# A change to a kernel

A Trainium2 kernel in raw Bass. Each change is traced through the code before it is run; then its result is given, and at the end why.

## The inputs

From the reference program:

~~~python
kernel_name = 'mk_xattn_ffn_d4_seqx_r8_e29c04'
~~~

The reference program's inputs, by name, type and shape:

~~~text
x: float32 [4, 512, 128]
ctx_1024: float32 [4, 77, 128]
mask_1x1xSxS2_fk1: float32 [1, 1, 512, 77]
mask_BxS2_bk1: bool [4, 77]
L0_xattn_Wq: float32 [128, 128]
L0_xattn_bq: float32 [128]
L0_xattn_Wk: float32 [128, 128]
L0_xattn_bk: float32 [128]
L0_xattn_Wv: float32 [128, 128]
L0_xattn_bv: float32 [128]
L0_xattn_Wo: float32 [128, 128]
L0_xattn_bo: float32 [128]
L0_ffn_gate_w: float32 [8, 128]
L0_ffn_w_up: float32 [8, 256, 128]
L0_ffn_w_down: float32 [8, 128, 256]
L0_ffn_expert_bias: float32 [8]
L1_xattn_Wq: float32 [128, 1024]
L1_xattn_Wkv: float32 [128, 2048]
L1_xattn_Wout: float32 [1024, 128]
L1_xattn_bout: float32 [128]
L1_ffn_gate_w: float32 [8, 128]
L1_ffn_gate_b: float32 [8]
L1_ffn_w1: float32 [8, 512, 128]
L1_ffn_b1: float32 [8, 512]
L1_ffn_w2: float32 [8, 128, 512]
L1_ffn_b2: float32 [8, 128]
L2_xattn_Wq: float32 [128, 1024]
L2_xattn_Wkv: float32 [128, 2048]
L2_xattn_Wo: float32 [1024, 128]
L2_xattn_bo: float32 [128]
L2_ffn_w1_w: float32 [512, 128]
L2_ffn_w1_s: float32 [512]
L2_ffn_w2_w: float32 [512, 128]
L2_ffn_w2_s: float32 [512]
L2_ffn_h1_w: float32 [512, 512]
L2_ffn_h1_s: float32 [512]
L2_ffn_h2_w: float32 [512, 512]
L2_ffn_h2_s: float32 [512]
L2_ffn_w3_w: float32 [128, 512]
L2_ffn_w3_s: float32 [128]
L3_xattn_Wq: float32 [128, 512]
L3_xattn_Wk: float32 [128, 512]
L3_xattn_Wv: float32 [128, 512]
L3_xattn_Wo: float32 [512, 128]
L3_xattn_bo: float32 [128]
L3_ffn_centroids: float32 [8, 128]
L3_ffn_w1: float32 [8, 128, 512]
L3_ffn_b1: float32 [8, 512]
L3_ffn_w2: float32 [8, 512, 128]
L3_ffn_b2: float32 [8, 128]
L3_ffn_gamma: float32 [8, 128]
L3_ffn_beta: float32 [8, 128]
~~~

## The kernel

This version passes the check below. Parts that the changes do not touch are left out, as marked.

~~~python
from contextlib import ExitStack
import numpy as np
import concourse.bass as bass
from concourse import mybir
F32 = mybir.dt.float32
F32R = mybir.dt.float32r
I32 = mybir.dt.int32
U32 = mybir.dt.uint32
U8 = mybir.dt.uint8
ALU = mybir.AluOpType
ACT = mybir.ActivationFunctionType
ET = mybir.EngineType
AX = mybir.AxisListType.X
P = 128
NT = 16
KEYS = 77
NB = 4
BK = NB * KEYS
NE = 8
EROWS = 2048 + P
SPARE = NE * EROWS
EPS = 1e-5
ROW = P + 4
VC = P + 16
TOK, FIRST, W0, W1 = P, P + 1, P + 2, P + 3
DUMP = 2 * 2048
YROWS = DUMP + 8 * P
HEADS = (16, 16, 16, 8)
ROUTED = (0, 1, 3)
TOPK = {0: 2, 1: 1, 3: 1}
HID = {0: 256, 1: 512, 3: 512}
BLOCKS = {0: 39, 1: 23, 3: 23}
GATE = {0: 0, 1: 1, 3: 2}
GROUPS = ([(0, 6), (6, 12), (12, 16)], [(0, 6), (6, 12), (12, 16)], [(0, 6), (6, 12), (12, 16)], [(0, 6), (6, 8)])
ON_DVE = (0, 6, 16, 6)
def spans(L):
    nt = -(-HEADS[L] * KEYS // P)
    return [list(range(0, 3)), *(list(range(q, min(q + 4, nt))) for q in range(3, nt, 4))]
def needs(L, q):
    last = min(P * spans(L)[q][-1] + P, HEADS[L] * KEYS) - 1
    return next(k for k, (_, h1) in enumerate(GROUPS[L]) if last < h1 * KEYS)
def part_of(L, part):
    return [0] if part == 0 else range(1, len(GROUPS[L]))
class Signal:
    def __init__(self, ctx, nc, name, events):
        self.sem = ctx.enter_context(nc.semaphore(name))
        self.value = {e: n + 1 for n, e in enumerate(events)}
        self.n = 0
    def at(self, *event):
        return self.sem, self.value[event]
    def up(self, *event):
        self.n += 1
        assert self.value[event] == self.n, (event, self.n)
        return self.sem
class Own:
    def __init__(self, ctx, nc, name):
        self.sem = ctx.enter_context(nc.semaphore(name))
        self.n = 0
    def at(self, n):
        return self.sem, n
    def up(self):
        self.n += 1
        return self.sem
class Transfers:
    def __init__(self, ctx, nc, name, events, ring):
        events = list(events)
        self.sems = [ctx.enter_context(nc.semaphore(f"{name}{k}")) for k in range(ring)]
        self.nth = {e: n for n, e in enumerate(events)}
        self.total = len(events)
    def at(self, *event):
        n = self.nth[event]
        return self.sems[n % len(self.sems)], 16 * (n // len(self.sems) + 1)
    def up(self, *event):
        return self.sems[self.nth[event] % len(self.sems)]
    def before(self, *event):
        n = self.nth[event]
        return self.sems[n % len(self.sems)], 16 * (n // len(self.sems))
    def ends(self):
        for k, s in enumerate(self.sems):
            n = len(range(k, self.total, len(self.sems)))
            if n:
                yield s, 16 * n
class Engine:
    def __init__(self, e):
        self.e, self.known = e, {}
    def wait_ge(self, sem, value):
        if value > self.known.get(id(sem), 0):
            self.known[id(sem)] = value
            self.e.wait_ge(sem, value)
def make_plan():
    plan = []
    sides = {}
    def put(*piece):
        plan.append(piece)
    def side(name, pieces):
        sides.setdefault(name, []).extend(pieces)
    def tick(n=1):
        for _ in range(n):
            for q in sides.values():
                if q and isinstance(q[0], int):
                    q[0] -= 1
                    if not q[0]:
                        q.pop(0)
                elif q:
                    plan.append(q.pop(0))
    def drain(*names):
        while any(sides.get(n) for n in (names or list(sides))):
            for n in names or list(sides):
                while sides.get(n) and isinstance(sides[n][0], int):
                    sides[n].pop(0)
                if sides.get(n):
                    plan.append(sides[n].pop(0))
    def norm_rows(u, L, g, near=(3, 9)):
        return [("ln", u, L, g, 0), ("ln", u, L, g, 1), ("ln", u, L, g, 2), near[0], ("ln", u, L, g, 3),
                ("ln", u, L, g, 4), ("ln", u, L, g, 5), ("ln", u, L, g, 6), ("ln", u, L, g, 7), near[1]]
    def backs(L, g):
        return [("back", L, g, c) for c in range(TOPK[L])]
    def combs(L, g):
        return [("comb", L, g, c) for c in range(TOPK[L])]
    def before(L, g):
        out = []
        if L in (1, 2):
            out += backs(L - 1, g) if g == 0 else [*backs(L - 1, g), 12]
            out += combs(L - 1, g)
        out += [*norm_rows("q", L, g), ("xt", "q", L, g)]
        if L == 0:
            out += [6, ("wq", g)]
        return out + ([("load", f"L{L + 1}k")] if g == 3 and L < 3 else [])
# ... lines 129 to 145 left out
    def keyside(L, v):
        out = []
        nh = HEADS[L]
        for q in range(nh // 8 + 1):
            if q < nh // 8:
                out.append(("prod", L, v, q))
            if q:
                out += [("fold", L, v, h) for h in range(8 * q - 8, 8 * q)]
        if v == 0:
            out += [("vwt", L, n, q) for n in range(NB) for q in range(len(spans(L)))]
        return out
    def live(s, *pieces):
        return [(*w[:-1], s - w[-1]) for w in pieces if 0 <= s - w[-1] < NT]
# ... lines 159 to 236 left out
        def until(*piece):
            if piece in rest:
                for p in rest[:rest.index(piece) + 1]:
                    put(*p)
                del rest[:rest.index(piece) + 1]
        def now(*pieces):
            for p in pieces:
                put(*p)
# ... lines 245 to 296 left out
    def woven(a, b):
        a, b = ([p for p in q if not isinstance(p, int)] for q in (a, b))
        n = 0
        for k, piece in enumerate(a):
            put(*piece)
            while n < len(b) * (k + 1) // len(a):
                put(*b[n])
                n += 1
        for piece in b[n:]:
            put(*piece)
    def values_and_rows(L):
        side_work = keyside(L, 0)
        vwt = [p for p in side_work if p[0] == "vwt"]
        norm = [p for p in norm_rows("q", L, 0) if not isinstance(p, int)]
        for piece in [*backs(L - 1, 0), *(p for p in side_work if p[0] != "vwt"), *combs(L - 1, 0), *norm[:2],
                      *vwt[:3], *norm[2:], *vwt[3:6], ("xt", "q", L, 0), *vwt[6:]]:
            put(*piece)
    def experts(L):
        nbk = BLOCKS[L]
        put("first", L)
        for s in range(nbk + 3):
            if s + 4 < nbk:
                put("block", L, s + 4)
            for d, what in enumerate(("X", "U", "H", "D")):
                if 0 <= s - d < nbk:
                    put(what, L, s - d)
# ... lines 323 to 328 left out
    def values(n):
        out = [("a0", n), 5] if n else []
        out += [("vbd", n), 6]
        for q in range(len(spans(0))):
            out += [("vw0", n, q), 3]
        return out
# ... lines 335 to 367 left out
    for piece in keyside(3, 0):
# ... lines 369 to 378 left out
def program(nc, D, O):
    with ExitStack() as ctx:
        body(nc, ctx, D, O)
def body(nc, ctx, D, O):
    plan = make_plan()
    def events(kind, *last):
        for k, *at in plan:
            if k == kind and (not last or at[-1] in last):
                yield tuple(at[:-1]) if last else tuple(at)
    def signal(name, *of):
        return Signal(ctx, nc, name, of[0] if len(of) == 1 and not isinstance(of[0], str) else events(*of))
    def ring(kinds, banks):
        turn = [p for p in plan if p[0] in kinds]
        return {p: banks[n % len(banks)] for n, p in enumerate(turn)}
    bank = [ctx.enter_context(nc.psum_tensor(f"bank{i}", [P, 512], F32))[:, :] for i in range(8)]
    nth_s = [p for p in plan if p[0] == "S"]
    bank_s = {p: n % (3 if p[1] == 0 else 4) for n, p in enumerate(nth_s)}
    bank_t = ring(("xt", "wq", "T", "Ot"), (4, 5))
    bank_k = ring(("k0", "v0", "fold", "vwt"), (0, 1, 2, 3))
    bank_x, bank_u, bank_h, bank_d = (ring((n,), b) for n, b in
                                      (("X", (6, 7)), ("U", (0, 1)), ("H", (2, 3)), ("D", (4, 5))))
    bank_f = ring(("mid",), (0, 1))
    bank_y = ring(("down",), (6, 7))
    OUT, MISC, SIDE = 6, 7, 3
    top = [-(-nc.sbuf_base // 64) * 64]
    def put(name, shape, dt=F32, at=None):
        n = int(np.prod(shape[1:])) * (1 if dt == U8 else 4)
        o = top[0] if at is None else at
        if at is None:
            top[0] += -(-n // 32) * 32
        t = nc.alloc_sbuf_tensor_at("s_" + name, shape, dt, offset=o)
        return t[tuple(slice(None) for _ in shape)]
# ... lines 411 to 430 left out
    gamT = put("gamT", [P, 8])
    betT = put("betT", [P, 8])
# ... lines 433 to 445 left out
    OH = put("OH", [P, 2, NT, 8])
    POS = put("POS", [P, NT, 8])
# ... lines 448 to 458 left out
    je = put("je", [P, 40], I32)
# ... lines 460 to 479 left out
    GM = put("GM", [P, 4, 512])
    VWf = put("VW", [P, NB * 10 * VC])
    VW = VWf[:, 0:NB * 10 * P].rearrange("p (n t c) -> p n t c", n=NB, c=P)
    VV = VWf.rearrange("p (n t c) -> p n t c", n=NB, c=VC)
    A = put("A", [P, NB, 16 * KEYS])
    at_s = top[0]
    S = [put(f"S{i}", [P, 16 * KEYS]) for i in range(3)]
    PT = [put(f"PT{i}", [P, 10, P]) for i in range(2)]
    xe = [put(f"xe{i}", [P, ROW]) for i in range(6)]
    xeT = [put(f"xeT{i}", [P, P]) for i in range(2)]
    yo = [put(f"yo{i}", [P, P]) for i in range(6)]
    Vbd = [put(f"Vbd{i}", [P, 16 * KEYS], at=at_m + 64 * KEYS * i) for i in range(2)]
    VWT = put("VWT", [P, NB, 16 * KEYS], at=at_s)
    hs, hT = ([put(f"h{n}{i}", [P, 512], at=at_s + 4096 * m + 2048 * i) for i in range(2)]
              for m, n in enumerate("sT"))
    at_f = at_k + 4 * 4 * 512
    fh, fl = ([put(f"f{n}{i}", [P, 4, 512], F32R, at=at_f + 16384 * i + 8192 * m) for i in range(3)]
              for m, n in enumerate("hl"))
    ff = [[put(f"ff{i}{m}", [P, 4, 512], at=at_f + 16384 * i + 8192 * m) for m in range(2)] for i in range(3)]
    ft = [put(f"ft{i}", [P, 512], at=at_f + 49152 + 2048 * i) for i in range(2)]
    f32t = [put(f"f32t{i}", [P, 512], at=at_f + 49152 + 4096 + 2048 * i) for i in range(4)]
    ob, oT = ([yb[k][:, i, :] for i in (0, 1)] for k in (0, 1))
    hh = put("hh", [P, 4096], F32R, at=at_m)
    hl = put("hl", [P, 4096], F32R, at=at_m + 16384)
    xf = [put(f"xf{i}", [P, 4, P], at=at_k + 2048 * i) for i in range(4)]
    up_w = {0: arena[:, 0:2048], 1: moe1, 3: moe1}
    down_w = {0: arena[:, 2048:4096], 1: moe2, 3: moe2}
    O1, O2, O5 = 0, 512, 5120
    xs, ys = {}, {}
    for L in ROUTED:
        xs[L] = nc.dram_tensor(f"xs_L{L}", [SPARE + P, ROW], F32, kind="Internal").ap()
        ys[L] = nc.dram_tensor(f"ys_L{L}", [YROWS, P], F32, kind="Internal").ap()
    def flat(ap):
        return ap.rearrange("p a b -> p (a b)")
    def rep(ap, n, at):
        v = ap.unsqueeze(at)
        shape = list(v.shape)
        shape[at] = n
        return v.broadcast_to(shape)
    def whole(t):
        return t[tuple(slice(None) for _ in t.shape)]
    LOADS = {
# ... lines 522 to 539 left out
    for L in (1, 2, 3):
# ... lines 541 to 543 left out
    load_sem = {name: ctx.enter_context(nc.semaphore("load_" + name)) for name in LOADS}
    def loaded(name):
        return load_sem[name], 16 * len(LOADS[name])
    def by_act(L, v):
        return v == 1 and L < 3
    def even_left(L, v, q):
        return prod_odd.at(L, v, q) if by_act(L, v) else prod_even.at(L, v, q)
    def on_dve_vwt(L, n, q):
        return (n * len(spans(L)) + q) % 2 == 1 if L == 3 else n == NB - 1
    k0_sum, v0_sum, vw0_sum = signal("k0_sum", "k0"), signal("v0_sum", "v0"), signal("vw0_sum", "vw0")
    prod_sum, fold_sum, vwt_sum = (signal(n + "_sum", n) for n in ("prod", "fold", "vwt"))
    xt_sum, wq_sum = signal("xt_sum", "xt"), signal("wq_sum", "wq")
    scores, turned, att_sum = signal("scores", "S"), signal("turned", "T"), signal("att_sum", "O")
    o_turned, wo_sum = signal("o_turned", "Ot"), signal("wo_sum", "Wo")
    gates, counted, tallied = signal("gates", "route", 0), signal("counted", "route", 9), signal("tallied", "sched", 0)
    x_sum, u_sum, h_sum, d_sum = (signal(n + "_sum", n) for n in ("X", "U", "H", "D"))
    gate_sum = signal("gate_sum", ((g, o, n) for k, *a in plan if k == "up" for g, o in [a] for n in (1, 2)))
    mid_sum, down_sum = signal("mid_sum", "mid"), signal("down_sum", "down")
    masks = signal("masks", "init")
    k0_key, a0_made = signal("k0_key", "k0"), signal("a0_made", "a0")
    prod_even = signal("prod_even", (a for a in events("prod") if not by_act(*a[:2])))
    fold_dve = signal("fold_dve", (a for a in events("fold") if a[1] == 0 and a[2] % 2 == 0))
# ... lines 566 to 576 left out
    tails = signal("tails", "sched", 2)
    block_row, block_expert = signal("block_row", "sched", 5), signal("block_expert", "sched", 6)
    cleared = signal("cleared", "sched", 7)
    tok_made = signal("tok_made", "tok")
    weighed = signal("weighed", "weigh", 2)
    tags = signal("tags", "X")
    x_back, u_back = signal("x_back", "X"), signal("u_back", (a for a in events("U") if a[0] != 0))
    y_made = signal("y_made", "D")
    comb = signal("comb", "comb")
    split_lo = signal("split_lo", "split")
    gated, low = signal("gated", "up"), signal("low", ((k, *a) for k, *a in plan if k == "up" or k == "mid" and a[0] == 0))
    scaled = signal("scaled", "down")
    ot_made = signal("ot_made", "Ot")
# ... lines 590 to 593 left out
    deviation = signal("deviation", "ln", 2)
    xhat = signal("xhat", (a[:3] for a in events("ln") if a[0] == "x" and a[3] == 7))
    xt_made, wq_made = signal("xt_made", "xt"), signal("wq_made", "wq")
    probs, pt_made = signal("probs", "E"), signal("pt_made", "T")
    sig_exp = signal("sig_exp", "sigm")
    hs_made, ht_made = signal("hs_made", (a for a in events("U") if a[0] == 0)), signal("ht_made", "H")
    split_hi = signal("split_hi", "split")
    gate_act = signal("gate_act", "up")
    high = signal("high", ((k, *a) for k, *a in plan if k == "up" or k == "mid" and a[0] == 0))
    mid_act = signal("mid_act", "mid")
    alpha_exp = signal("alpha_exp", (a[:2] for a in events("weigh") if a[0] == 3 and a[2] == 0))
    tok_sum = signal("tok_sum", "tok")
    filled, vbd_made = signal("filled", "init"), signal("vbd_made", "vbd")
# ... lines 607 to 618 left out
    for kind in ("xt", "S", "back", "X", "wq"):
        for n, at in enumerate(a for a in events(kind) if kind != "S" or a[2] == 0):
            use[kind, at] = n
    for n, at in enumerate(a for a in events("xt") if a[0] == "q"):
        use["xTq", at] = n
    for n, at in enumerate(a for a in events("xt") if a[0] == "r"):
# ... lines 625 to 627 left out
    use.update({("gate", a): n for n, a in enumerate(r_of)})
    tile = [(L, i) for L in range(4) for i in range(NT)]
    nth = {t: n for n, t in enumerate(tile)}
    y_of = list(events("back"))
    blocks = [(L, j) for L in ROUTED for j in range(BLOCKS[L])]
    block_n = {b: n for n, b in enumerate(blocks)}
    def xTq_of(L, g):
        return xTq[use["xTq", ("q", L, g)] % 2]
    def xTr_of(L, g):
        return xf[g] if L == 2 else xTr[use["gate", ("r", L, g)] % 2]
    def x_before(L, i):
        if L == 0:
            return loaded(f"x{i // 4}")
        if L == 3:
            return x_ffn.at(i)
        return comb.at(L - 1, i // 4, TOPK[L - 1] - 1)
    def key_ready(L, n):
        return a0_made.at(n) if L == 0 else fold_act.at(L, 1, HEADS[L] - 1)
    def s_left(L, i, k):
        if L in (0, 2):
            return moved.at(L, i, k)
        if GROUPS[L][k][0] < ON_DVE[L]:
            return shifted.at(L, i, k)
        return probs.at(L, i, k)
    def vwt_left(L, n, q):
        return vwt_dve.at(L, n, q) if on_dve_vwt(L, n, q) else vwt_act.at(L, n, q)
    def fold_left(L, v, h):
        return fold_act.at(L, v, h) if v == 1 or h % 2 else fold_dve.at(L, v, h)
    def value_ready(L, n):
        if L == 0:
            return [vw0_made.at(n, len(spans(0)) - 1)]
        nq = len(spans(L))
        return [vwt_left(L, n, q) for q in range(nq)]
    def tensor_program():
        pe = Engine(nc.tensor)
        empty = {}
        mm, turn = nc.tensor.matmul, nc.tensor.transpose
        expert = {}
        def free(b):
            if b in empty:
                pe.wait_ge(*empty[b])
        def expert_of(L, j):
            pe.wait_ge(*block_expert.at(L))
            expert[j] = nc.values_load(je[0:1, j:j + 1], engines=[ET.PE], min_val=0, max_val=NE - 1,
                                       skip_runtime_bounds_check_because="by construction")
        for piece in plan:
            kind, *at = piece
            if kind == "k0":
                b = bank_k[piece]
                pe.wait_ge(*loaded("k0"))
                mm(bank[b][:, 0:BK], wk[:, 0:P], ctxT, start=True, stop=True).then_inc(k0_sum.up(), 1)
                empty[b] = k0_key.at()
            elif kind == "v0":
                b = bank_k[piece]
                pe.wait_ge(*loaded("v0"))
                mm(bank[b][:, 0:BK], wv[:, 0:P], ctxT, start=True, stop=True).then_inc(v0_sum.up(), 1)
                empty[b] = v0_val.at()
            elif kind == "vw0":
# ... lines 686 to 792 left out
            elif kind == "Wo":
                i, = at
                pe.wait_ge(*ot_made.at(i))
                pe.wait_ge(*loaded("v0"))
                free(SIDE)
                mm(bank[SIDE][:, 0:P], oT[i % 2], wo[:, 0, :], start=True, stop=True).then_inc(wo_sum.up(i), 1)
                empty[SIDE] = x_att.at(0, i)
            elif kind == "route":
                L, g, st = at
                if st == 0:
                    pe.wait_ge(*xt_made.at("r", L, g))
                    pe.wait_ge(*loaded("const"))
                    free(MISC)
                    for t in range(4):
# ... lines 807 to 810 left out
                elif st == 9:
# ... lines 812 to 815 left out
                    mm(bank[MISC][:, 192:224], tri, asg, start=True, stop=False)
                    mm(bank[MISC][:, 192:224], ones, flat(Eb), start=False, stop=True).then_inc(counted.up(L, g), 1)
                    empty[MISC] = placed.at(L, g)
            elif kind == "tok":
                pe.wait_ge(*loaded("const"))
                pe.wait_ge(*filled.at())
                free(MISC)
                mm(bank[MISC][:, 0:1], tri, ones[:, 0:1], start=True, stop=True).then_inc(tok_sum.up(), 1)
                empty[MISC] = tok_made.at()
            elif kind == "sched":
                L, st = at
                if st == 0:
                    pe.wait_ge(*assigned.at(L, 3))
                    free(OUT)
                    mm(bank[OUT][:, 0:8], ones, Sg, start=True, stop=True).then_inc(tallied.up(L), 1)
                    empty[OUT] = tails.at(L)
            elif kind == "X":
                L, j = at
                b, n = bank_x[piece], block_n[L, j]
                pe.wait_ge(*block_in.at(L, j))
                free(b)
                turn(bank[b][:, 0:P], xe[n % 6][:, 0:P], ident).then_inc(x_sum.up(L, j), 1)
                empty[b] = x_back.at(L, j)
            elif kind == "U":
                L, j = at
                b, q, hid = bank_u[piece], j % 2, HID[L]
                expert_of(L, j)
                pe.wait_ge(*loaded(f"L{L}w"))
                pe.wait_ge(*x_back.at(L, j))
                free(b)
                mm(bank[b][:, 0:hid], xeT[q], up_w[L][:, bass.ds(expert[j] * hid, hid)],
                   start=True, stop=True).then_inc(u_sum.up(L, j), 1)
                empty[b] = (hs_made if L == 0 else u_back).at(L, j)
            elif kind == "H":
                L, j = at
                b, q = bank_h[piece], j % 2
                pe.wait_ge(*(hs_made if L == 0 else u_back).at(L, j))
                free(b)
                for t in range(HID[L] // P):
                    w = turn(bank[b][:, P * t:P * t + P], hs[q][:, P * t:P * t + P], ident)
                w.then_inc(h_sum.up(L, j), 1)
                empty[b] = ht_made.at(L, j)
            elif kind == "D":
                L, j = at
                b, q, hid = bank_d[piece], j % 2, HID[L]
                pe.wait_ge(*ht_made.at(L, j))
                free(b)
                for t in range(hid // P):
                    w = mm(bank[b][:, 0:P], hT[q][:, P * t:P * t + P], down_w[L][:, bass.ds(expert[j] * hid + P * t, P)],
                           start=t == 0, stop=t == hid // P - 1)
                w.then_inc(d_sum.up(L, j), 1)
                empty[b] = y_made.at(L, j)
            elif kind == "up":
                g, o = at
                pe.wait_ge(*xt_made.at("r", 2, g))
                pe.wait_ge(*loaded("L2w"))
                for n, off, b in ((1, O1, 2), (2, O2, 3)):
                    free(b)
                    mm(bank[b], arena[:, off + P * o:off + P * o + P], flat(xf[g]), start=True,
                       stop=True).then_inc(gate_sum.up(g, o, n), 1)
                    empty[b] = gate_act.at(g, o) if n == 1 else gated.at(g, o)
            elif kind == "mid":
# ... lines 878 to 901 left out
    def ffn_place(h, g):
        first = {0: (0, 1, 2), 1: (2, 0, 2), 2: (1, 2, 0), 3: (0, 1, 0)}
        return first[g][h]
    def ffn_free(h, g):
        return {(0, 2): mid_sum.at(1, 0, 3), (0, 3): mid_sum.at(1, 1, 3),
                (1, 1): mid_sum.at(0, 0, 3), (1, 2): down_sum.at(7), (1, 3): mid_sum.at(0, 2, 3),
                (2, 0): mid_sum.at(0, 1, 3), (2, 1): mid_sum.at(0, 1, 3),
                (2, 2): mid_sum.at(0, 3, 3), (2, 3): mid_sum.at(0, 3, 3)}.get((h, g))
    def vector_program():
# ... lines 911 to 913 left out
        after = {}
        def again():
            dve.wait_ge(*own.at(own.n))
        for piece in plan:
# ... lines 918 to 1196 left out
            elif kind == "sched":
# ... lines 1198 to 1219 left out
                elif st == 4:
                    again()
                    v.tensor_tensor(a, rep(ij, 8, 2), rep(first, nbk, 1), ALU.is_ge)
                    v.tensor_tensor(c, rep(ij, 8, 2), rep(cum, nbk, 1), ALU.is_lt)
                    v.tensor_scalar(tlf, first, -128.0, float(-SPARE), ALU.mult, ALU.add).then_inc(own.up(), 1)
                    again()
                    v.tensor_tensor(d, a, c, ALU.mult)
# ... lines 1227 to 1240 left out
                elif st == 6:
                    again()
                    v.tensor_copy(je[:, 0:nbk], jf[0][:, 0:nbk]).then_inc(block_expert.up(L), 1)
                else:
                    dve.wait_ge(*tallied.at(L))
                    dve.wait_ge(*placed.at(L, 3))
                    v.memset(Sg, 0.0).then_inc(cleared.up(L), 1)
            elif kind == "X":
                L, j = at
                n, b = block_n[L, j], bank_x[piece]
                dve.wait_ge(*x_sum.at(L, j))
                if j >= 2:
                    dve.wait_ge(*u_sum.at(L, j - 2))
                if L == 3:
                    after["expert", j] = expert_on_dve(dve, L, j)
                    dve.wait_ge(*loaded("const"))
                    e = after["expert", j]
                    v.tensor_scalar(xeT[j % 2], bank[b][:, 0:P], gamT[:, bass.ds(e, 1)], betT[:, bass.ds(e, 1)],
                                    ALU.mult, ALU.add).then_inc(x_back.up(L, j), 1)
                else:
                    v.tensor_copy(xeT[j % 2], bank[b][:, 0:P]).then_inc(x_back.up(L, j), 1)
                row, k = xe[n % 6], n % 8
                dve.wait_ge(*block_in.at(L, j))
                if n >= 8:
                    dve.wait_ge(*returned.at(*blocks[n - 8]))
                if L == 0:
                    v.tensor_scalar(sel[j % 2], row[:, FIRST:FIRST + 1], jf[0][:, j:j + 1], 2048.0, ALU.not_equal,
                                    ALU.mult).then_inc(own.up(), 1)
# ... lines 1269 to 1272 left out
                elif L == 1:
                    v.tensor_scalar(yi[k], row[:, TOK:TOK + 1], dump[:, k:k + 1], None,
                                    ALU.min).then_inc(tags.up(L, j), 1)
                else:
                    v.tensor_scalar(yi[k], row[:, TOK:TOK + 1], dump[:, k:k + 1], None, ALU.min)
                    v.tensor_copy(yw[k], row[:, W0:W0 + 1]).then_inc(tags.up(L, j), 1)
            elif kind == "U":
                L, j = at
                if L != 0:
                    dve.wait_ge(*u_sum.at(L, j))
                    if j >= 2:
                        dve.wait_ge(*h_sum.at(L, j - 2))
                    v.tensor_copy(hs[j % 2], bank[bank_u[piece]]).then_inc(u_back.up(L, j), 1)
            elif kind == "D":
                L, j = at
                dve.wait_ge(*d_sum.at(L, j))
                if j >= 6:
                    dve.wait_ge(*returned.at(L, j - 6))
                src = bank[bank_d[piece]][:, 0:P]
                k = block_n[L, j] % 8
                dve.wait_ge(*tags.at(L, j))
                if L == 0:
                    v.tensor_scalar(yo[j % 6], src, yw[k], None, ALU.mult).then_inc(y_made.up(L, j), 1)
                else:
                    e = after["expert", j] if L == 3 else expert_on_dve(dve, L, j)
                    dve.wait_ge(*loaded("L1b" if L == 1 else "L3b"))
                    w = v.tensor_tensor(yo[j % 6], src, b2bc[:, bass.ds(e * P, P)], ALU.add)
                    if L == 3:
                        w.then_inc(own.up(), 1)
                        again()
                        w = v.tensor_scalar(yo[j % 6], yo[j % 6], yw[k], None, ALU.mult)
# ... lines 1304 to 1349 left out
    ffn_part = [p for p in plan if p[0] == "up" or p[0] == "mid" and p[1] == 0]
    ffn_n = {p: n for n, p in enumerate(ffn_part)}
    def expert_on_dve(dve, L, j):
        dve.wait_ge(*block_expert.at(L))
        return nc.values_load(je[0:1, j:j + 1], engines=[ET.DVE], min_val=0, max_val=NE - 1,
                              skip_runtime_bounds_check_because="by construction")
    def gm_free(L, v):
        before = [a for a in events("fold")]
        at = before.index((L, v, 0))
        return fold_sum.at(*before[at - 1]) if at else vw0_sum.at(NB - 1, len(spans(0)) - 1)
    def att_sum_before(L):
        return att_sum.at(L - 1, NT - 1)
    def vwt_room(L):
        out = [turned.at(L - 1, NT - 1, len(spans(L - 1)) - 1), att_sum.at(L - 1, NT - 1)]
        if L - 1 in ROUTED:
            out.append(d_sum.at(L - 1, BLOCKS[L - 1] - 1))
        return out
    def s_room(L, i):
        out = []
        if (L, i) in nth and nth[L, i] >= 3:
            a, b = tile[nth[L, i] - 3]
            out.append(turned.at(a, b, len(spans(a)) - 1))
        if i < 3 and L:
            out.append(vwt_sum.at(L, NB - 1, len(spans(L)) - 1))
        return out
    def vw_parts(L, n, q, b):
        cols = HEADS[L] * KEYS
        ts = spans(L)[q]
        t0 = ts[0]
        full = [t for t in ts if P * t + P <= cols]
        if full:
            yield flat(VW[:, n, full[0]:full[-1] + 1, :]), b[:, P * (full[0] - t0):P * (full[-1] - t0) + P]
        for t in ts:
            if t not in full:
                m = cols - P * t
                yield VW[0:m, n, t, :], b[0:m, P * (t - t0):P * (t - t0) + P]
    def value_parts(n, q):
        ts, b = spans(0)[q], bank[MISC]
        full = [t for t in ts if P * t + P <= 16 * KEYS]
        yield (VV[:, n, full[0]:full[-1] + 1, 0:P],
               b[:, 0:P * len(full)].rearrange("p (t c) -> p t c", c=P))
        for t in ts[len(full):]:
            m = 16 * KEYS - P * t
            yield VV[0:m, n, t, 0:P], b[0:m, P * (t - ts[0]):P * (t - ts[0]) + P]
    def scalar_program():
        act = Engine(nc.scalar)
        a = nc.scalar.activation
        own = Own(ctx, nc, "own_act")
        nc.scalar.preload_act_table_set("natural_log_exp_and_others")
        for piece in plan:
            kind, *at = piece
            if kind == "load" and at[0] in ("hmask", "x1", "x3", "ident"):
                for dst, src in LOADS[at[0]]:
                    nc.scalar.dma_start(dst, src).then_inc(load_sem[at[0]], 16)
            elif kind == "v0":
                act.wait_ge(*v0_sum.at())
                act.wait_ge(*loaded("k0"))
                a(GM[:, 1, 0:BK], bank[bank_k[piece]][:, 0:BK], ACT.Identity,
                  bias=bcol[:, 2:3]).then_inc(v0_val.up(), 1)
            elif kind == "vw0":
                n, q = at
# ... lines 1411 to 1422 left out
            elif kind == "fold":
                L, v, h = at
                if v == 1 or h % 2:
                    act.wait_ge(*fold_sum.at(L, v, h))
                    if v == 1:
                        act.wait_ge(*scores.at(L - 1, NT - 1, len(GROUPS[L - 1]) - 1))
                    else:
                        for token in vwt_room(L):
                            act.wait_ge(*token)
                    a((VWT, A)[v][:, :, h * KEYS:(h + 1) * KEYS],
                      bank[bank_k[piece]][:, 0:BK].rearrange("p (n k) -> p n k", k=KEYS), ACT.Copy,
                      scale=(1.0, float(64 ** -0.5))[v]).then_inc(fold_act.up(L, v, h), 1)
            elif kind == "vwt":
                L, n, q = at
# ... lines 1437 to 1442 left out
            elif kind == "ln":
                u, L, g, st = at
                if st == 2:
                    act.wait_ge(*variance.at(u, L, g))
                    a(nv[u][1], nv[u][0], ACT.Ln).then_inc(own.up(), 1)
                    act.wait_ge(*own.at(own.n))
                    a(nv[u][2], nv[u][1], ACT.Exp, scale=-0.5).then_inc(deviation.up(u, L, g), 1)
                elif st == 7 and u == "x":
                    act.wait_ge(*scale_made.at(u, L, g))
# ... lines 1452 to 1484 left out
            elif kind == "E":
# ... lines 1486 to 1491 left out
                else:
                    act.wait_ge(*peaks.at(L, i, k))
                    for token in s_room(L, i):
                        act.wait_ge(*token)
                    src = S[s][:, c0:c1] if L == 0 else bank[bank_s["S", L, i, k]][:, 0:c1 - c0]
                    for h in range(h0, h1):
# ... lines 1498 to 1511 left out
            elif kind == "T":
                L, i, q = at
                k, C, b = nth[L, i] % 2, HEADS[L] * KEYS, bank[bank_t[piece]]
                act.wait_ge(*turned.at(L, i, q))
                if nth[L, i] >= 2:
                    act.wait_ge(*att_sum.at(*tile[nth[L, i] - 2]))
                if i < 2 and L:
                    act.wait_ge(*vwt_sum.at(L, NB - 1, len(spans(L)) - 1))
                t0 = spans(L)[q][0]
                full = [t for t in spans(L)[q] if P * t + P <= C]
# ... lines 1522 to 1529 left out
            elif kind == "sigm":
                L, g = at
                act.wait_ge(*gates.at(L, g))
                a(ra[0], bank[MISC][:, 128:160].rearrange("p (t e) -> p t e", e=8), ACT.Exp,
                  scale=-1.0).then_inc(sig_exp.up(L, g), 1)
            elif kind == "tail":
                L, e = at
                if e % 2:
                    zero_tail(act, nc.scalar, ET.Activation, L, e)
            elif kind == "U":
                L, j = at
                if L == 0:
                    act.wait_ge(*u_sum.at(L, j))
                    if j >= 2:
                        act.wait_ge(*h_sum.at(L, j - 2))
                    a(hs[j % 2][:, 0:256], bank[bank_u[piece]][:, 0:256], ACT.Relu).then_inc(hs_made.up(L, j), 1)
            elif kind == "H":
                L, j = at
                b, q = bank[bank_h[piece]], j % 2
                if L != 0:
                    act.wait_ge(*block_expert.at(L))
                    e = nc.values_load(je[0:1, j:j + 1], engines=[ET.Activation], min_val=0, max_val=NE - 1,
                                       skip_runtime_bounds_check_because="by construction")
                    act.wait_ge(*loaded("L1b" if L == 1 else "L3b"))
                act.wait_ge(*h_sum.at(L, j))
                if j >= 2:
                    act.wait_ge(*d_sum.at(L, j - 2))
                if L == 0:
                    w = a(hT[q][:, 0:256], b[:, 0:256], ACT.Square)
                else:
                    for t in range(4):
                        w = a(hT[q][:, P * t:P * t + P], b[:, P * t:P * t + P], ACT.Relu,
                              bias=b1T[:, bass.ds(e * 4 + t, 1)])
                w.then_inc(ht_made.up(L, j), 1)
            elif kind == "split":
                n, = at
                act.wait_ge(*loaded("L2w"))
                act.wait_ge(*d_sum.at(1, BLOCKS[1] - 1))
                a(hh[:, 512 * n:512 * n + 512], arena[:, 1024 + 512 * n:1536 + 512 * n],
                  ACT.Copy).then_inc(split_hi.up(n), 1)
            elif kind == "up":
                g, o = at
                n, place = ffn_n["up", g, o], ffn_place(0, g)
                act.wait_ge(*gate_sum.at(g, o, 1))
                act.wait_ge(*loaded("const"))
                act.wait_ge(*x_att.at(2, NT - 1))
                if ffn_n["up", g, o] and o >= 2:
                    act.wait_ge(*gated.at(g, o - 2))
                a(ft[o % 2], bank[2], ACT.Silu, scale=scol[:, 0, o:o + 1]).then_inc(gate_act.up(g, o), 1)
                act.wait_ge(*gated.at(g, o))
                if ffn_free(0, g):
                    act.wait_ge(*ffn_free(0, g))
                a(fh[place][:, o, :], f32t[n % 4], ACT.Copy).then_inc(high.up("up", g, o), 1)
            elif kind == "mid":
# ... lines 1584 to 1586 left out
                if h == 0:
                    n, place = ffn_n["mid", h, g, o], ffn_place(1, g)
                    act.wait_ge(*low.at(*ffn_part[n - 4]))
                    a(f32t[n % 4], b, ACT.Gelu, scale=scol[:, 2, o:o + 1]).then_inc(mid_act.up(h, g, o), 1)
                    act.wait_ge(*mid_act.at(h, g, o))
                    if ffn_free(1, g):
                        act.wait_ge(*ffn_free(1, g))
                    a(fh[place][:, o, :], f32t[n % 4], ACT.Copy).then_inc(high.up("mid", h, g, o), 1)
                else:
                    if ffn_free(2, g):
                        act.wait_ge(*ffn_free(2, g))
                    a(ff[ffn_place(2, g)][g % 2][:, o, :], b, ACT.Gelu,
                      scale=scol[:, 3, o:o + 1]).then_inc(mid_act.up(h, g, o), 1)
            elif kind == "tables":
                nc.scalar.preload_act_table_set("natural_log_exp_and_others")
            elif kind == "weigh":
                L, g, st = at
                if L == 3 and st == 0:
                    act.wait_ge(*assigned.at(3, g))
                    a(ysf[:, 0, :], wgt[:, 0, 4 * g:4 * g + 4], ACT.Exp, scale=-1.0).then_inc(alpha_exp.up(3, g), 1)
    def q_room(L, g):
        n = use["xTq", ("q", L, g)]
        a, b = q_of[n - 2][1:]
        return scores.at(a, 4 * b + 3, len(GROUPS[a]) - 1)
    def zero_tail(engine, e, et, L, k):
        engine.wait_ge(*tails.at(L))
        engine.wait_ge(*tok_made.at())
        v = nc.values_load(tl[0:1, k:k + 1], engines=[et], min_val=k * EROWS, max_val=k * EROWS + 2048,
                           skip_runtime_bounds_check_because="a count is at most 2048")
        if ROUTED.index(L):
            engine.wait_ge(*tail_zero.before(L, k))
        e.dma_start(xs[L][bass.ds(v, P), :], zero).then_inc(tail_zero.up(L, k), 16)
# ... lines 1619 to 1621 left out
        for piece in plan:
# ... lines 1623 to 1689 left out
    def sync_program():
# ... lines 1691 to 1693 left out
        def first_row(L, j):
            row[j] = nc.values_load(jr[0:1, j:j + 1], engines=[ET.SP], min_val=0, max_val=SPARE,
                                    skip_runtime_bounds_check_because="by construction")
        def block(L, j):
            n = block_n[L, j]
            if block_in.before(L, j)[1]:
                sp.wait_ge(*block_in.before(L, j))
            if n >= 6:
                sp.wait_ge(*x_sum.at(*blocks[n - 6]))
                sp.wait_ge(*tags.at(*blocks[n - 6]))
            q.dma_start(xe[n % 6], xs[L][bass.ds(row[j], P), :]).then_inc(block_in.up(L, j), 16)
        for piece in plan:
# ... lines 1706 to 1736 left out
            elif kind == "first":
                L, = at
# ... lines 1739 to 1776 left out
def kernel(**inputs):
# ... lines 1778 to 1781 left out
    I = {k: _np.asarray(v) for k, v in inputs.items()}
    def cols(w):
        k, n = w.shape
        return w.reshape(k // 128, 128, n).transpose(1, 0, 2)
    def flat(w):
        return w.reshape(w.shape[0], -1)
    def wide(v):
        return _np.broadcast_to(v.reshape(1, -1), (128, v.size))
    f4 = _np.float32
    A = {}
# ... lines 1792 to 1807 left out
    for L, o in (("L1", "Wout"), ("L2", "Wo")):
# ... lines 1809 to 1834 left out
    arrays, D = {}, {}
    for name, a in A.items():
        a = _np.ascontiguousarray(a)
        arrays["in_" + name] = a
        D[name] = nc.dram_tensor("in_" + name, a.shape, _mybir.dt.from_np(a.dtype), kind="ExternalInput").ap()
    out = nc.dram_tensor("out_0", (128, 16, 128), _mybir.dt.float32, kind="ExternalOutput").ap()
# ... lines 1841 to 1845 left out
~~~

## The check

Each version is built for the chip and then run in the instruction-level simulator with its race detector on. The run must end, and the outputs must be finite and agree with the reference within bounds. A version can fail by a data race, a semaphore race, a deadlock, NaN or inf, wrong values, a read of memory that it has not written, or a refusal by the build. The simulator fills memory that was never written with NaN and refuses most reads of bytes that still belong to an earlier tile.

## Change 1, to the kernel above

~~~diff
--- before.py
+++ after.py
@@ -395,8 +395,8 @@
     bank_s = {p: n % (3 if p[1] == 0 else 4) for n, p in enumerate(nth_s)}
     bank_t = ring(("xt", "wq", "T", "Ot"), (4, 5))
     bank_k = ring(("k0", "v0", "fold", "vwt"), (0, 1, 2, 3))
-    bank_x, bank_u, bank_h, bank_d = (ring((n,), b) for n, b in
-                                      (("X", (6, 7)), ("U", (0, 1)), ("H", (2, 3)), ("D", (4, 5))))
+    bank_x, bank_h, bank_d = (ring((n,), b) for n, b in (("X", (6, 7)), ("H", (2, 3)), ("D", (4, 5))))
+    bank_u = {p: p[2] % (2 if p[1] == 0 else 4) for p in plan if p[0] == "U"}
     bank_f = ring(("mid",), (0, 1))
     bank_y = ring(("down",), (6, 7))
     OUT, MISC, SIDE = 6, 7, 3
@@ -499,6 +499,7 @@
     ft = [put(f"ft{i}", [P, 512], at=at_f + 49152 + 2048 * i) for i in range(2)]
     f32t = [put(f"f32t{i}", [P, 512], at=at_f + 49152 + 4096 + 2048 * i) for i in range(4)]
     ob, oT = ([yb[k][:, i, :] for i in (0, 1)] for k in (0, 1))
+    wu = [hs[0], hs[1], put("wu2", [P, 512], at=at_s + 8192)]
     hh = put("hh", [P, 4096], F32R, at=at_m)
     hl = put("hl", [P, 4096], F32R, at=at_m + 16384)
     xf = [put(f"xf{i}", [P, 4, P], at=at_k + 2048 * i) for i in range(4)]
@@ -556,7 +557,8 @@
     scores, turned, att_sum = signal("scores", "S"), signal("turned", "T"), signal("att_sum", "O")
     o_turned, wo_sum = signal("o_turned", "Ot"), signal("wo_sum", "Wo")
     gates, counted, tallied = signal("gates", "route", 0), signal("counted", "route", 9), signal("tallied", "sched", 0)
-    x_sum, u_sum, h_sum, d_sum = (signal(n + "_sum", n) for n in ("X", "U", "H", "D"))
+    x_sum, u_sum, d_sum = (signal(n + "_sum", n) for n in ("X", "U", "D"))
+    h_sum = signal("h_sum", (a for a in events("H") if a[0] == 0))
     gate_sum = signal("gate_sum", ((g, o, n) for k, *a in plan if k == "up" for g, o in [a] for n in (1, 2)))
     mid_sum, down_sum = signal("mid_sum", "mid"), signal("down_sum", "down")
     masks = signal("masks", "init")
@@ -580,7 +582,8 @@
     tok_made = signal("tok_made", "tok")
     weighed = signal("weighed", "weigh", 2)
     tags = signal("tags", "X")
-    x_back, u_back = signal("x_back", "X"), signal("u_back", (a for a in events("U") if a[0] != 0))
+    x_back = signal("x_back", (a for a in events("X") if a[0] != 3))
+    up_made = signal("up_made", (a for a in events("X") if a[0] != 0))
     y_made = signal("y_made", "D")
     comb = signal("comb", "comb")
     split_lo = signal("split_lo", "split")
@@ -597,6 +600,7 @@
     probs, pt_made = signal("probs", "E"), signal("pt_made", "T")
     sig_exp = signal("sig_exp", "sigm")
     hs_made, ht_made = signal("hs_made", (a for a in events("U") if a[0] == 0)), signal("ht_made", "H")
+    x_scaled = signal("x_scaled", (a for a in events("X") if a[0] == 3))
     split_hi = signal("split_hi", "split")
     gate_act = signal("gate_act", "up")
     high = signal("high", ((k, *a) for k, *a in plan if k == "up" or k == "mid" and a[0] == 0))
@@ -631,6 +635,8 @@
     y_of = list(events("back"))
     blocks = [(L, j) for L in ROUTED for j in range(BLOCKS[L])]
     block_n = {b: n for n, b in enumerate(blocks)}
+    def x_turned(L, j):
+        return (x_scaled if L == 3 else x_back).at(L, j)
     def xTq_of(L, g):
         return xTq[use["xTq", ("q", L, g)] % 2]
     def xTr_of(L, g):
@@ -835,21 +841,29 @@
                 pe.wait_ge(*block_in.at(L, j))
                 free(b)
                 turn(bank[b][:, 0:P], xe[n % 6][:, 0:P], ident).then_inc(x_sum.up(L, j), 1)
-                empty[b] = x_back.at(L, j)
+                empty[b] = x_turned(L, j)
             elif kind == "U":
                 L, j = at
                 b, q, hid = bank_u[piece], j % 2, HID[L]
                 expert_of(L, j)
-                pe.wait_ge(*loaded(f"L{L}w"))
-                pe.wait_ge(*x_back.at(L, j))
+                pe.wait_ge(*x_turned(L, j))
                 free(b)
-                mm(bank[b][:, 0:hid], xeT[q], up_w[L][:, bass.ds(expert[j] * hid, hid)],
-                   start=True, stop=True).then_inc(u_sum.up(L, j), 1)
-                empty[b] = (hs_made if L == 0 else u_back).at(L, j)
-            elif kind == "H":
+                if L == 0:
+                    pe.wait_ge(*loaded("L0w"))
+                    mm(bank[b][:, 0:hid], xeT[q], up_w[L][:, bass.ds(expert[j] * hid, hid)],
+                       start=True, stop=True).then_inc(u_sum.up(L, j), 1)
+                    empty[b] = hs_made.at(L, j)
+                else:
+                    pe.wait_ge(*up_made.at(L, j))
+                    for t in range(4):
+                        w = mm(bank[b][:, P * t:P * t + P], wu[j % 3][:, P * t:P * t + P], xeT[q],
+                               start=True, stop=True)
+                    w.then_inc(u_sum.up(L, j), 1)
+                    empty[b] = ht_made.at(L, j)
+            elif kind == "H" and at[0] == 0:
                 L, j = at
                 b, q = bank_h[piece], j % 2
-                pe.wait_ge(*(hs_made if L == 0 else u_back).at(L, j))
+                pe.wait_ge(*hs_made.at(L, j))
                 free(b)
                 for t in range(HID[L] // P):
                     w = turn(bank[b][:, P * t:P * t + P], hs[q][:, P * t:P * t + P], ident)
@@ -859,6 +873,8 @@
                 L, j = at
                 b, q, hid = bank_d[piece], j % 2, HID[L]
                 pe.wait_ge(*ht_made.at(L, j))
+                if L != 0:
+                    pe.wait_ge(*loaded(f"L{L}w"))
                 free(b)
                 for t in range(hid // P):
                     w = mm(bank[b][:, 0:P], hT[q][:, P * t:P * t + P], down_w[L][:, bass.ds(expert[j] * hid + P * t, P)],
@@ -1245,20 +1261,20 @@
                     dve.wait_ge(*tallied.at(L))
                     dve.wait_ge(*placed.at(L, 3))
                     v.memset(Sg, 0.0).then_inc(cleared.up(L), 1)
+            elif kind == "first" and at[0] != 0:
+                L, = at
+                dve.wait_ge(*turned.at(L, NT - 1, len(spans(L)) - 1))
+                after["expert", 0] = up_weights(dve, L, 0)
             elif kind == "X":
                 L, j = at
                 n, b = block_n[L, j], bank_x[piece]
-                dve.wait_ge(*x_sum.at(L, j))
-                if j >= 2:
-                    dve.wait_ge(*u_sum.at(L, j - 2))
-                if L == 3:
-                    after["expert", j] = expert_on_dve(dve, L, j)
-                    dve.wait_ge(*loaded("const"))
-                    e = after["expert", j]
-                    v.tensor_scalar(xeT[j % 2], bank[b][:, 0:P], gamT[:, bass.ds(e, 1)], betT[:, bass.ds(e, 1)],
-                                    ALU.mult, ALU.add).then_inc(x_back.up(L, j), 1)
-                else:
+                if L != 3:
+                    dve.wait_ge(*x_sum.at(L, j))
+                    if j >= 2:
+                        dve.wait_ge(*u_sum.at(L, j - 2))
                     v.tensor_copy(xeT[j % 2], bank[b][:, 0:P]).then_inc(x_back.up(L, j), 1)
+                if L != 0 and j + 1 < BLOCKS[L]:
+                    after["expert", j + 1] = up_weights(dve, L, j + 1)
                 row, k = xe[n % 6], n % 8
                 dve.wait_ge(*block_in.at(L, j))
                 if n >= 8:
@@ -1276,13 +1292,6 @@
                 else:
                     v.tensor_scalar(yi[k], row[:, TOK:TOK + 1], dump[:, k:k + 1], None, ALU.min)
                     v.tensor_copy(yw[k], row[:, W0:W0 + 1]).then_inc(tags.up(L, j), 1)
-            elif kind == "U":
-                L, j = at
-                if L != 0:
-                    dve.wait_ge(*u_sum.at(L, j))
-                    if j >= 2:
-                        dve.wait_ge(*h_sum.at(L, j - 2))
-                    v.tensor_copy(hs[j % 2], bank[bank_u[piece]]).then_inc(u_back.up(L, j), 1)
             elif kind == "D":
                 L, j = at
                 dve.wait_ge(*d_sum.at(L, j))
@@ -1294,7 +1303,7 @@
                 if L == 0:
                     v.tensor_scalar(yo[j % 6], src, yw[k], None, ALU.mult).then_inc(y_made.up(L, j), 1)
                 else:
-                    e = after["expert", j] if L == 3 else expert_on_dve(dve, L, j)
+                    e = after["expert", j]
                     dve.wait_ge(*loaded("L1b" if L == 1 else "L3b"))
                     w = v.tensor_tensor(yo[j % 6], src, b2bc[:, bass.ds(e * P, P)], ALU.add)
                     if L == 3:
@@ -1353,6 +1362,13 @@
         dve.wait_ge(*block_expert.at(L))
         return nc.values_load(je[0:1, j:j + 1], engines=[ET.DVE], min_val=0, max_val=NE - 1,
                               skip_runtime_bounds_check_because="by construction")
+    def up_weights(dve, L, j):
+        e = expert_on_dve(dve, L, j)
+        dve.wait_ge(*loaded(f"L{L}w"))
+        if j >= 3:
+            dve.wait_ge(*u_sum.at(L, j - 3))
+        nc.vector.tensor_copy(wu[j % 3], up_w[L][:, bass.ds(e * 512, 512)]).then_inc(up_made.up(L, j), 1)
+        return e
     def gm_free(L, v):
         before = [a for a in events("fold")]
         at = before.index((L, v, 0))
@@ -1395,6 +1411,11 @@
         act = Engine(nc.scalar)
         a = nc.scalar.activation
         own = Own(ctx, nc, "own_act")
+        expert = {}
+        def expert_on_act(L, j):
+            act.wait_ge(*block_expert.at(L))
+            return nc.values_load(je[0:1, j:j + 1], engines=[ET.Activation], min_val=0, max_val=NE - 1,
+                                  skip_runtime_bounds_check_because="by construction")
         nc.scalar.preload_act_table_set("natural_log_exp_and_others")
         for piece in plan:
             kind, *at = piece
@@ -1536,6 +1557,15 @@
                 L, e = at
                 if e % 2:
                     zero_tail(act, nc.scalar, ET.Activation, L, e)
+            elif kind == "X" and at[0] == 3:
+                L, j = at
+                expert[j] = expert_on_act(L, j)
+                act.wait_ge(*loaded("const"))
+                act.wait_ge(*x_sum.at(L, j))
+                if j >= 2:
+                    act.wait_ge(*u_sum.at(L, j - 2))
+                a(xeT[j % 2], bank[bank_x[piece]][:, 0:P], ACT.Identity, bias=betT[:, bass.ds(expert[j], 1)],
+                  scale=gamT[:, bass.ds(expert[j], 1)]).then_inc(x_scaled.up(L, j), 1)
             elif kind == "U":
                 L, j = at
                 if L == 0:
@@ -1545,13 +1575,11 @@
                     a(hs[j % 2][:, 0:256], bank[bank_u[piece]][:, 0:256], ACT.Relu).then_inc(hs_made.up(L, j), 1)
             elif kind == "H":
                 L, j = at
-                b, q = bank[bank_h[piece]], j % 2
+                b, q = bank[bank_h[piece] if L == 0 else bank_u["U", L, j]], j % 2
                 if L != 0:
-                    act.wait_ge(*block_expert.at(L))
-                    e = nc.values_load(je[0:1, j:j + 1], engines=[ET.Activation], min_val=0, max_val=NE - 1,
-                                       skip_runtime_bounds_check_because="by construction")
+                    e = expert[j] if L == 3 else expert_on_act(L, j)
                     act.wait_ge(*loaded("L1b" if L == 1 else "L3b"))
-                act.wait_ge(*h_sum.at(L, j))
+                act.wait_ge(*(h_sum if L == 0 else u_sum).at(L, j))
                 if j >= 2:
                     act.wait_ge(*d_sum.at(L, j - 2))
                 if L == 0:
~~~

### Trace

1. The diff, hunk by hunk.
- `bank_u` becomes j % 2 for L=0 and j % 4 (banks 0..3) for L=1 and 3. `bank_x`, `bank_h` and `bank_d` stay.
- `wu` = `hs[0]`, `hs[1]` and `wu2` at `at_s + 8192`, three weight slots of 2048 bytes.
- `h_sum` has only L=0 events.
- `x_back` loses L=3, `u_back` goes, and `up_made` (DVE, L=1 and 3) and `x_scaled` (ACT, L=3) arrive.
- `x_turned` selects between `x_scaled` and `x_back`.
- PE: U for L≠0 issues four matmuls with `wu` stationary and `xeT` moving. H for L≠0 disappears. D gains the weight-load wait.
- DVE: `first` and X copy weights, X of L=3 no longer scales, and U is removed. D takes the stored expert.
- ACT: X of L=3 scales and shifts. H of L≠0 reads the U bank.

2. Bytes of `wu`. Each S tile has 16*77*4 = 4928 bytes, a multiple of 32, so S0 is 0..4928 from `at_s`, S1 4928..9856, S2 9856..14784, and PT0 starts at 14784. `hs` covers 0..4096, `hT` 4096..8192 and `wu2` 8192..10240. The slots are disjoint from `hT`, lie inside S1 and S2, and miss PT. VWT (19712 bytes from `at_s`) covers all of it. No space is added.

3. Can the first weight copy overwrite live scores? DVE at `first` does `dve.wait_ge(*turned.at(L, NT - 1, len(spans(L)) - 1))`. For L=1 that is tile 31's last transpose, and tiles 29, 30 and 31 hold slots 2, 0 and 1. The Trainium skill says matmuls start and complete in program order, so all earlier transposes of S and the `vwt` reads of VWT are complete. Writers of S precede the transposes that consume them. For L=3 the unused upper columns of S last held L=2's FFN buffers, used before L=3's attention. The single wait also covers slots 1 and 2, since later copies sit behind it on DVE.

4. Does the next layer write the region too soon? `vwt_room(2)` includes `d_sum.at(1, 22)`. D(22) follows U(22) on PE, which waited for `up_made(22)`, so every copy and read is done. `s_room` for i<3 waits for the last `vwt_sum`, behind the folds. After L=3 no layer follows.

5. Rotation of `wu`. DVE makes weights 0 at `first`, and weights j+1 at X(j).
- X(0): weights 1, slot 1, no wait. X(1): weights 2, slot 2, no wait.
- X(2): weights 3, slot 0, waits `u_sum(0)`, after slot 0's reader.
- X(10): weights 11, slot 2, waits `u_sum(8)`, and 8 % 3 = 2.
- X(21): weights 22, slot 1, waits `u_sum(19)`. X(22): `j + 1 < 23` is false.
That is 23 increments of `up_made`, one per X event, in order j = 0..22. `Signal.up` asserts exactly that order. Each U(j) waits for `up_made.at(L, j)`.

6. Values. The old path formed x·W as [tokens, 512] and transposed each 128 columns. The new matmul with lhsT = W chunk t [d, hidden] and rhs = `xeT` [d, tokens] gives [hidden, tokens] directly. That is the layout in which `b1T` at `e * 4 + t` is a per-partition bias. All operands are fp32, as before. D consumes `hT` in the same chunks.

7. Four `start=True` matmuls share one bank. The Trainium skill's PSUM page says `first_mm` clears bits of the whole bank, not data. Each quarter is finished by its own matmul and nothing accumulates later, so the clears cost nothing. 4*128 columns fill 2 KiB exactly.

8. Bank reuse. U(0..3) take banks 0..3 through `free(b)`, whatever piece used them last, and leave `empty[b] = ht_made(L, j)`. U(4) waits for `ht_made(0)`, whose increment rides on the last of four ACT reads. ScalarE is strict FIFO by the skill. U(22), bank 2, waits for `ht_made(18)`. DVE reads only banks 6/7 (L=1) and 4/5 here, so no two engines meet in a bank. PE's own wait separates its writes from ACT's reads.

9. Can the longer hold of a U bank close a cycle? A plan step s gives X(s), U(s-1), H(s-2), D(s-3). PE U(s-1) needs `ht_made(s-5)`, an ACT piece of step s-3. ACT H(s-2) needs `u_sum(s-2)` from step s-1 and `d_sum(s-4)` from step s-1. DVE's weights s+1 need `u_sum(s-2)`, also step s-1. D(s-3) needs `ht_made(s-3)` from step s-1. All point backward. A bank 0..3 piece between U and H would be dangerous, since its release now lies one step later. The loop in `experts` puts only X, U, H, D and block inside. `order`, `after` and `finish` are partly unseen, so no interleaving can be shown there.

10. X for L=3 on ACT. It waits `block_expert`, `const`, `x_sum(j)` and, for j ≥ 2, `u_sum(j-2)`, the last reader of the same `xeT`. For j=0,1 the previous writer was DVE in L=1. PE read that before making `x_sum(3, 0)`, which orders the ACT write. Identity with [P,1] bias and scale computes scale*in+bias, which is legal on ScalarE and needs no new table by the skill. PE waits `x_scaled` through `x_turned` both for U and for the x bank.

11. Removed waits. DVE U took `u_sum(j)` and `h_sum(j-2)`, which guarded only the bank read and `hs`. Both accesses are gone. DVE X of L=3 no longer waits `x_sum`, but its row reads still wait `block_in`, and the row's reload waits `x_sum` and `tags`. ACT H's write of `hT[q]` keeps `d_sum(j-2)`. Printed references to `u_back`, or to `h_sum` for L≠0, do not remain.

12. Weight loads. DVE waits `loaded(L1w/L3w)` before copying from `moe1`, and PE waits before D. Could the load depend on DVE work behind `first`? Its issue lies in `sync_program`, partly left out, so nothing is shown. Refilling `moe1` for L=3 is safe against DVE's reads if it is gated on any last U or D of L=1, since U(22) follows copy 22.

13. Expert values. `after["expert", j]` is set at `first` or X(j-1) and used at D(j), about five live on DVE. L=3 overwrites the L=1 keys in order. ACT keeps about three. One net semaphore is added.

14. The riskiest new access is the copy into `wu2` over S1/S2, closed by the `turned` wait at `first` and by `u_sum(j-3)` afterwards. No fault follows from the printed lines. The residual risk is the unseen load order and unseen bank interleaving. The forecast is a pass.

Verdict before the run: it passes the check (chance of passing: 80 in 100).

### Result

The version passed the check. It also gave the right result on a Trainium2 chip.

## Why change 1 passed

A near version deadlocked:

~~~text
DeadlockException: Deadlock detected!
simulate(): machine quiescent with 5 timeline(s) still parked — deadlock:
  Core 0: DVE waits for PE, PE waits for DVE.
  Core 0: DVE is stuck at I-8684 (EventSemaphore, just before kernel.py:1364): D_sum (Sem140) is 39 and must be >= 62. PE I-3112 (Matmult, kernel.py:880) would add 1, but comes 27 instructions after I-3055, where PE is stuck; 45 more instructions would add to it.
  Core 0: PE is stuck at I-3055 (EventSemaphore, just before kernel.py:859): x_back (Sem170) is 39 and must be >= 40. DVE I-8697 (TensorCopy, kernel.py:1276) would add 1, but comes 4 instructions after I-8684, where DVE is stuck; 22 more instructions would add to it.
[cut]
~~~

From that version to this one:

~~~diff
--- before.py
+++ after.py
@@ -1264,6 +1264,5 @@
             elif kind == "first" and at[0] != 0:
                 L, = at
-                for token in vwt_room(L + 1):
-                    dve.wait_ge(*token)
+                dve.wait_ge(*turned.at(L, NT - 1, len(spans(L)) - 1))
                 after["expert", 0] = up_weights(dve, L, 0)
             elif kind == "X":
~~~

The place that could most easily break is DVE's first weight copy into `wu[0]`, which overlays the S tiles. It must wait for S's last reader, but not for anything behind that copy.

`dve.wait_ge(*turned.at(L, NT - 1, len(spans(L)) - 1))` does this. The last transposes read S, and PE matmuls finish in program order (Trainium skill). The slots end at `at_s + 10240`, below PT at 14784, so `att_sum` is not needed. `u_sum(j-3)` guards later slot reuse.

The near version waited on all of `vwt_room(L + 1)`. At L=1 that includes `d_sum.at(1, 22)`, value 39 + 23 = 62. The message shows DVE needing 62 with `D_sum` at 39, the L=0 total. PE is stuck at I-3055 needing `x_back` 40, the increment of X(1, 0). DVE makes it with TensorCopy I-8697, after I-8684 where it is stuck. D(1, 22) comes after that U on PE, so the cycle is closed.

The deciding rule, from the code and confirmed by the message, is that an in-order engine must not wait for a value that depends on its own later instruction. `vwt_room` suits the next layer's value folds, where the whole expert phase is already past.

The trace in hindsight. The forecast was right. Step 3 decided it: `turned` covers S's readers. Step 4 noted that `vwt_room(2)` holds `d_sum.at(1, 22)`, the very wait that deadlocks if moved to `first`. One line of step 2 is false: it puts all the slots inside S1 and S2, but `hs[0]` and `hs[1]` (0..4096 from `at_s`) lie inside S0 (0..4928), and only `wu2` (8192..10240) spans S1 and S2. The verdict does not change, because the `turned` wait covers the readers of all three S tiles. Step 9 traced cycles for the X, U, H and D loop but never tested the new `first` wait for one; step 3 tested it only for overwrite. Steps 9 and 12 rested on left-out lines for bank interleaving and load order. The pass settles that neither deadlocks or races in the simulator, and the chip run gave the right result.

To carry over. When a new phase reuses memory under an older phase's buffers, check that its first-write wait covers the last reader, and that no token in it depends on work behind that wait on the same engine. A wait list written for the following phase, such as `vwt_room(L + 1)`, can include the current phase's own end.
